# A change to a kernel

A Trainium2 kernel in raw Bass. Each change is traced through the code before it is run; then its result is given, and at the end why.

## The inputs

From the reference program:

~~~python
kernel_name = 'mk_flamingo_gated_d4_seqx_r8_74ab02'
~~~

The reference program's inputs, by name, type and shape:

~~~text
x: float32 [32, 128, 128]
ctx_2048: float32 [32, 128, 256]
itok_Bx1_68_817: int32 [32, 1]
mask_BxS2_fk1: float32 [32, 128]
mask_BxS2_if0: int32 [32, 128]
g_xattn: float32 [4]
g_ffn: float32 [4]
L0_xattn_W_src: float32 [256, 256]
L0_xattn_b_src: float32 [256]
L0_xattn_W_tgt: float32 [128, 128]
L0_xattn_b_tgt: float32 [128]
L0_xattn_W_out: float32 [128, 256]
L0_xattn_b_out: float32 [128]
L0_ffn_W_gate: float32 [128, 8]
L0_ffn_b_gate: float32 [8]
L0_ffn_W1: float32 [8, 128, 128]
L0_ffn_b1: float32 [8, 128]
L0_ffn_W2: float32 [8, 128, 128]
L0_ffn_b2: float32 [8, 128]
L1_xattn_W_in: float32 [128, 128]
L1_xattn_b_in: float32 [128]
L1_xattn_g_res: float32 [128]
L1_xattn_g_init: float32 [256]
L1_ffn_router_w: float32 [128, 16]
L1_ffn_wg_r: float32 [16, 128, 32]
L1_ffn_wu_r: float32 [16, 128, 32]
L1_ffn_wd_r: float32 [16, 32, 128]
L1_ffn_wg_s: float32 [2, 128, 64]
L1_ffn_wu_s: float32 [2, 128, 64]
L1_ffn_wd_s: float32 [2, 64, 128]
L2_xattn_Wq: float32 [128, 1024]
L2_xattn_Wkv: float32 [256, 2048]
L2_xattn_null_kv: float32 [2, 64]
L2_xattn_Wout: float32 [1024, 128]
L2_xattn_ln_scale: float32 [128]
L2_xattn_ln_bias: float32 [128]
L2_ffn_attention_mask: float32 [4, 1, 512, 512]
L2_ffn_position_ids: int32 [4, 512]
L2_ffn_router_w: float32 [128, 1]
L2_ffn_router_b: float32 [1]
L2_ffn_wq: float32 [128, 128]
L2_ffn_wk: float32 [128, 128]
L2_ffn_wv: float32 [128, 128]
L2_ffn_wo: float32 [128, 128]
L2_ffn_w1: float32 [128, 512]
L2_ffn_w2: float32 [512, 128]
L2_ffn_ln1: float32 [128]
L2_ffn_ln2: float32 [128]
L3_xattn_b: float32 [128]
L3_ffn_W_exp: float32 [128, 512]
L3_ffn_b_exp: float32 [512]
L3_ffn_up_weights: float32 [9, 256, 2, 2]
L3_ffn_up_bias: float32 [512]
L3_ffn_down_weights: float32 [9, 256, 2, 2]
L3_ffn_W_con: float32 [512, 128]
L3_ffn_b_con: float32 [128]
L3_ffn_down_bias: float32 [128]
~~~

## The kernel

This version passes the check below. Parts that the changes do not touch are left out, as marked.

~~~python
from contextlib import ExitStack
import concourse.bass as bass
from concourse import mybir
F32 = mybir.dt.float32
BF16 = mybir.dt.bfloat16
I32 = mybir.dt.int32
U32 = mybir.dt.uint32
ALU = mybir.AluOpType
ACT = mybir.ActivationFunctionType
AX = mybir.AxisListType
P = 128
NB = 32
D = 128
DC = 256
G4 = 4
# ... lines 16 to 22 left out
SEL = 16
KEEP = 15
def done(n):
    return n + BASE
def bc(ap, shape):
    return ap.broadcast_to(shape)
def setup_block(nc, K, A):
    with ExitStack() as c:
        def sb(name, shape, dt=F32):
            return c.enter_context(nc.sbuf_tensor(name, shape, dt))
        def sem(name):
            return c.enter_context(nc.semaphore(name))
# ... lines 35 to 125 left out
def ln_statistics(nc, K, v, chain):
# ... lines 127 to 140 left out
class Attention:
    def __init__(self, nc, c, tag, groups, seqs, first, extra, psum_steps, shared=()):
        self.groups, self.seqs, self.tag = groups, seqs, tag
        self.units = seqs * groups
        self.turns = NB // seqs
        self.sched, self.copies_first = [], []
        for i in range(first, first + self.units):
            steps, others = [], []
            for kind, j in (("T", i), ("S", i + 2), ("V", i - 1)):
                unit = j % self.units
# ... lines 151 to 159 left out
        def sem(name):
            return c.enter_context(nc.semaphore(f"{tag}_{name}"))
        self.scores_ready = sem("scores_ready")
        self.max_ready = sem("max_ready")
        self.shifted = sem("shifted")
        self.exp_ready = sem("exp_ready")
        self.turned = sem("turned")
        self.turned_copied = sem("turned_copied")
        self.summed = sem("summed")
        self.recip_ready = sem("recip_ready")
        self.null_ready = sem("null_ready")
        self.weighed = sem("weighed")
        self.normed = sem("normed")
        self.ln_chain = sem("ln_chain")
        self.rstd_ready = sem("rstd_ready")
        self.centred_ready = sem("centred_ready")
        self.xn_ready = sem("xn_ready")
        self.wait_carried = sem("wait_carried")
        self.x_done = sem("x_done")
        self.j_steps = [(ahead, s) for ahead, s in self.sched if s[0] in psum_steps]
        assert len(self.j_steps) % 2 == 0
        self.j_ready = {s: sem(f"ready_{s}") for s in psum_steps}
        self.copied = {s: sem(f"copied_{s}") for s in psum_steps}
        self.shared = shared
    def run(self, engine, step_of, copies_first=False):
        sched = self.copies_first if copies_first else self.sched
        for ahead, step in sched:
# ... lines 187 to 191 left out
        for ahead, step in sched:
            if not ahead:
                step_of(self.turns - 1, step)
    def unit(self, it, k, g):
        return self.units * it + self.groups * k + g
    def j_index(self, kind, k):
        return [s for _, s in self.j_steps].index((kind, k))
    def j_bank(self, kind, k):
        return self.j_index(kind, k) % 2
# ... lines 201 to 214 left out
        return done((2 if kind in self.shared else 1) * n)
def start_counts(engine, sems):
    for s in sems:
        engine.sem_inc(s, BASE)
class Buffers:
    pass
def attn_buffers(nc, c, tag):
    def sb(name, shape, dt=F32):
        return c.enter_context(nc.sbuf_tensor(f"{tag}_{name}", shape, dt))
    B = Buffers()
    B.shift = sb("shift", [P, 2, 4])
    B.exp = sb("exp", [P, 2, 4, P])
    B.expT = sb("expT", [P, 2, 4, P])
    B.max = sb("max", [P, 2, 4])
    B.rec = sb("rec", [P, 2, 4])
    B.null = sb("null", [P, 4, 4])
    B.sum = sb("sum", [P, 2, 4])
    return B
def pe_turn(nc, K, pe, a, B, it, k, g, ready):
    u = a.unit(it, k, g)
    s = (a.groups * k + g) % 2
    pe.wait_ge(ready, done(u + 1))
    pe.wait_ge(a.turned_copied, done(u - 1))
    for h in range(4):
        m = nc.tensor.transpose(K.T[:, s, h * P:(h + 1) * P], B.exp[:, s, h, :], K.w["ident"][:, :])
    m.then_inc(a.turned, 1)
def pe_values(nc, K, pe, a, B, it, k, g, values, width):
    u = a.unit(it, k, g)
    s = (a.groups * k + g) % 2
    pe.wait_ge(a.turned_copied, done(u + 1))
    pe.wait_ge(a.normed, done(u - 1))
    for h in range(4):
        m = nc.tensor.matmul(K.O[:, s, h * width:(h + 1) * width], B.expT[:, s, h, :], values(h),
                             start=True, stop=True)
    m.then_inc(a.summed, 1)
def dve_shift(nc, K, v, a, B, it, k, g, scale, clamp=False):
    u = a.unit(it, k, g)
    s = (a.groups * k + g) % 2
    scores = K.S[:, s, :].rearrange("p (h k) -> p h k", h=4)
    v.wait_ge(a.scores_ready, done(u + 1))
    v.wait_ge(a.exp_ready, done(u - 1))
    nc.vector.tensor_reduce(B.max[:, s, :], scores, AX.X, ALU.max).then_inc(a.max_ready, 1)
    v.wait_ge(a.max_ready, done(u + 1))
    if clamp:
        nc.vector.tensor_scalar(B.shift[:, s, :], B.max[:, s, :], 0.0, -scale, ALU.max, ALU.mult).then_inc(a.shifted, 1)
    else:
        nc.vector.tensor_scalar(B.shift[:, s, :], B.max[:, s, :], -scale, None, ALU.mult).then_inc(a.shifted, 1)
def act_exp(nc, K, act, a, B, it, k, g, scale, null=False):
    u = a.unit(it, k, g)
    s = (a.groups * k + g) % 2
    act.wait_ge(a.shifted, done(u + 1))
    if null:
        act.wait_ge(a.weighed, done(u - 3))
        nc.scalar.activation(B.null[:, g, :], B.shift[:, s, :], ACT.Exp).then_inc(a.null_ready, 1)
    act.wait_ge(a.turned, done(u - 1))
    for h in range(4):
        sums = {"accum_out": B.sum[:, s, h:h + 1]} if null else {}
        m = nc.scalar.activation(B.exp[:, s, h, :], K.S[:, s, h * P:(h + 1) * P], ACT.Exp, bias=B.shift[:, s, h:h + 1],
                                 scale=scale, **sums)
    m.then_inc(a.exp_ready, 1)
def act_copy_turned(nc, K, act, a, B, it, k, g):
    u = a.unit(it, k, g)
    s = (a.groups * k + g) % 2
    act.wait_ge(a.turned, done(u + 1))
    act.wait_ge(a.summed, done(u - 1))
    nc.scalar.copy(B.expT[:, s, :, :], K.T[:, s, :].rearrange("p (h k) -> p h k", h=4)).then_inc(a.turned_copied, 1)
def dve_norm(nc, K, v, a, B, it, k, g, out, width):
    u = a.unit(it, k, g)
    s = (a.groups * k + g) % 2
    o = K.O[:, s, 0:4 * width].rearrange("p (h w) -> p h w", h=4)
    v.wait_ge(a.summed, done(u + 1))
    nc.vector.reciprocal(B.rec[:, s, :].unsqueeze(2), o[:, :, width - 1:width]).then_inc(a.recip_ready, 1)
    v.wait_ge(a.recip_ready, done(u + 1))
    nc.vector.tensor_tensor(out, o[:, :, 0:width - 1], bc(B.rec[:, s, :].unsqueeze(2), [P, 4, width - 1]),
                            ALU.mult).then_inc(a.normed, 1)
def pool_rstd(nc, K, pool, ln_chain, rstd_ready):
    pool.wait_ge(ln_chain, 7)
    for own in (slice(0, G4), slice(G4, NB)):
        nc.gpsimd.tensor_tensor(K.rstd[:, own], K.var[:, own], K.neg_half[:, own], ALU.pow).then_inc(rstd_ready, 1)
def pool_normalise(nc, K, pool, a, xn, turn, k):
    b = a.seqs * turn + k
    own = bass.ds(b, 1)
    if k == 0:
        seqs = bass.ds(b, a.seqs)
        nc.gpsimd.tensor_tensor(K.rstd[:, seqs], K.var[:, seqs], K.neg_half[:, 0:a.seqs], ALU.pow).then_inc(a.rstd_ready, 1)
    pool.wait_ge(a.copied["x"], done(b - 1))
    pool.sem_inc(a.wait_carried, 1)
    nc.gpsimd.tensor_tensor(xn[:, k % 2, :], K.x[:, b, :], bc(K.mean[:, own], [P, D]), ALU.subtract).then_inc(a.centred_ready, 1)
    if k == 0:
        pool.wait_ge(a.rstd_ready, done(turn + 1))
    pool.wait_ge(a.centred_ready, done(b + 1))
    pool.sem_inc(a.wait_carried, 1)
# ... lines 307 to 492 stand in the diff
        turn(2 * pair + 1, 1, False)
    turn(TURNS4 - 2, 0, False)
    turn(TURNS4 - 1, 1, True)
def normalise4(nc, K, v, it, xn, xn_ready, used):
    v.wait_ge(used, done(it))
    for j in range(G4):
        b = 4 * it + j
        n = nc.vector.tensor_scalar(xn[:, j, :], K.x[:, b, :], K.mean[:, bass.ds(b, 1)], K.rstd[:, bass.ds(b, 1)],
                                    ALU.subtract, ALU.mult)
    n.then_inc(xn_ready, 1)
TOP2_STEPS = 5
def top2_buffers(sb, experts):
    return {"value": sb("top_value", [P, G4, 8]), "index": sb("top_index", [P, G4, 8], U32), "place": sb("top_place", [P, G4, 2]),
            "equal": sb("top_equal", [P, G4, 2, experts]), "chosen": sb("top_chosen", [P, G4, experts])}
def top2(nc, K, v, top, score, experts, at, step, carried):
    v.sem_inc(carried, 1)
    for j in range(G4):
        m = nc.vector.max(top["value"][:, j, :], score[:, j, :])
    m.then_inc(step, 1)
    v.wait_ge(step, at(1))
    v.sem_inc(carried, 1)
    for j in range(G4):
        m = nc.vector.max_index(top["index"][:, j, :], top["value"][:, j, :], score[:, j, :])
    m.then_inc(step, 1)
    v.wait_ge(step, at(2))
    nc.vector.tensor_copy(top["place"][:, :, :], top["index"][:, :, 0:2]).then_inc(step, 1)
    v.wait_ge(step, at(3))
    shape = [P, 2, experts]
    for j in range(G4):
        m = nc.vector.tensor_tensor(top["equal"][:, j, :, :], bc(K.w["iota_row"][:, 0:experts].unsqueeze(1), shape),
                                    bc(top["place"][:, j, :].unsqueeze(2), shape), ALU.is_equal)
    m.then_inc(step, 1)
    v.wait_ge(step, at(4))
    nc.vector.tensor_tensor(top["chosen"][:, :, :], top["equal"][:, :, 0, :], top["equal"][:, :, 1, :], ALU.add).then_inc(step, 1)
    v.wait_ge(step, at(5))
def layer0_ffn(nc, K, A):
    E = EXPERTS0
    with ExitStack() as c:
        def sb(name, shape, dt=F32):
            return c.enter_context(nc.sbuf_tensor(f"f0_{name}", shape, dt))
        def sem(name):
            return c.enter_context(nc.semaphore(f"f0_{name}"))
        xn = sb("xn", [P, G4, D])
        xnT = sb("xnT", [P, 2, G4 * P])
        score = sb("score", [P, G4, E])
        top = top2_buffers(sb, E)
# ... lines 539 to 544 left out
        ln_chain = sem("ln_chain")
        rstd_ready = sem("rstd_ready")
        xn_ready = sem("xn_ready")
# ... lines 548 to 555 left out
        bias_ready = sem("bias_ready")
# ... lines 557 to 563 left out
        with nc.Block() as block:
# ... lines 565 to 569 left out
            def _(pool):
                pool_rstd(nc, K, pool, ln_chain, rstd_ready)
                pool.wait_ge(up_loaded, 16)
                pool.wait_ge(K.w_loaded[7], K.w_count[7])
# ... lines 574 to 582 left out
                        m = nc.tensor.transpose(K.T[:, 0, j * P:(j + 1) * P], xn[:, j, :], K.w["ident"][:, :])
# ... lines 584 to 597 left out
                        m = nc.tensor.transpose(K.J[0:E, 1, j * P:(j + 1) * P], weight[:, s, j, :], K.w["ident"][:, :])
# ... lines 599 to 706 left out
                            nc.vector.tensor_tensor(K.hot[:, :, :], bc(K.w["ident"][:, :].unsqueeze(1), [P, NB, P]),
                                                    bc(K.plug[:, :].unsqueeze(2), [P, NB, P]), ALU.mult)
# ... lines 709 to 718 left out
def butterfly(nc, pool, rows, spare, w, fold, transposed):
    R = rows.shape[1]
    n = 0
    for r in range(R):
        src, dst = rows[:, r, :], spare[:, r, :]
        for stage in (reversed(range(9)) if transposed else range(9)):
# ... lines 725 to 738 left out
            src, dst = dst, src
# ... lines 740 to 743 left out
def layer1_attention(nc, K, A):
# ... lines 745 to 748 left out
    with ExitStack() as c:
        def sb(name, shape, dt=F32):
            return c.enter_context(nc.sbuf_tensor(f"l1_{name}", shape, dt))
        def sem(name):
            return c.enter_context(nc.semaphore(f"l1_{name}"))
# ... lines 754 to 766 left out
        ln_chain = sem("ln_chain")
# ... lines 768 to 774 left out
        turned = sem("turned")
        hT_ready = sem("hT_ready")
        sum_ready = sem("sum_ready")
        x_done = sem("x_done")
        with nc.Block() as block:
# ... lines 780 to 837 left out
            def _(pool):
                start_counts(pool, [scales_ready])
                pool.wait_ge(pre, 9)
                with pool.Fori(0, TURNS4) as it:
                    own = bass.ds(G4 * it, G4)
# ... lines 843 to 855 left out
                def turn(it, s, last):
                    if not last:
                        prepare(it + 1, 1 - s)
# ... lines 859 to 873 left out
                        m = nc.tensor.transpose(K.T[:, s, j * P:(j + 1) * P], hn[:, j, :], K.w["ident"][:, :])
# ... lines 875 to 892 left out
def layer1_ffn(nc, K, A):
    E = EXPERTS1
    CH = 5
    with ExitStack() as c:
        def sb(name, shape, dt=F32):
            return c.enter_context(nc.sbuf_tensor(f"f1_{name}", shape, dt))
        def sem(name):
            return c.enter_context(nc.semaphore(f"f1_{name}"))
        xn = sb("xn", [P, G4, D])
        xnT = sb("xnT", [P, 2, G4 * P])
# ... lines 903 to 905 left out
        top = top2_buffers(sb, E)
# ... lines 907 to 914 left out
        ln_chain = sem("ln_chain")
        rstd_ready = sem("rstd_ready")
        xn_ready = sem("xn_ready")
# ... lines 918 to 922 left out
        exp_ready = sem("exp_ready")
# ... lines 924 to 932 left out
        x_done = sem("x_done")
# ... lines 934 to 937 left out
        with nc.Block() as block:
# ... lines 939 to 956 left out
                        m = nc.tensor.transpose(K.J[:, 0, j * P:(j + 1) * P], xn[:, j, :], K.w["ident"][:, :])
# ... lines 958 to 967 left out
                        m = nc.tensor.transpose(K.J[0:E, 0, j * P:(j + 1) * P], comb[:, j, :], K.w["ident"][:, :])
# ... lines 969 to 1007 left out
            def _(act):
# ... lines 1009 to 1018 left out
                def exp(it):
# ... lines 1020 to 1042 left out
            def _(v):
# ... lines 1044 to 1063 left out
                def step(it, n, ins):
# ... lines 1065 to 1115 left out
def layer2_attention(nc, K, A):
    H, HD, NT = 16, 64, 8
    UNITS = 2 * NB
    HALF = NT // 2
    scale = float(HD) ** -0.5
    with ExitStack() as c:
        def sb(name, shape, dt=F32):
            return c.enter_context(nc.sbuf_tensor(f"l2_{name}", shape, dt))
        def sem(name):
            return c.enter_context(nc.semaphore(f"l2_{name}"))
        ctxT = sb("ctxT", [P, 4, 2, P])
        xn = sb("xn", [P, 2, D])
        xnT = sb("xnT", [P, 2, P])
        qT = sb("qT", [P, 2, NT, P])
        kT = sb("kT", [P, 2, NT, P])
        vals = sb("vals", [P, 2, NT, P])
        exp = sb("exp", [P, 2, NT, P + 1])
        expT = sb("expT", [P, NT, P])
        attnT = sb("attnT", [P, 2, NT, P])
        top = sb("top", [P, 2, NT])
        rec = sb("rec", [P, 2, NT])
        xb = sb("xb", [P, 2, D])
# ... lines 1138 to 1145 left out
        ctx_loaded = [sem(f"ctx_loaded{k}") for k in range(4)]
        prepared = sem("prepared")
        ln_chain = sem("ln_chain")
        rstd_ready = sem("rstd_ready")
        xn_ready = sem("xn_ready")
        x_turned = sem("x_turned")
        xT_copied = sem("xT_copied")
        k_ready = sem("k_ready")
        k_copied = sem("k_copied")
        q_ready = sem("q_ready")
        q_copied = sem("q_copied")
        v_ready = sem("v_ready")
        v_copied = sem("v_copied")
        scores_ready = sem("scores_ready")
        max_ready = sem("max_ready")
        clamped = sem("clamped")
        shifted = sem("shifted")
        exp_ready = sem("exp_ready")
        sum_ready = sem("sum_ready")
        recip_ready = sem("recip_ready")
        weighed = sem("weighed")
        turned = sem("turned")
        turned_copied = sem("turned_copied")
        summed = sem("summed")
        attn_copied = sem("attn_copied")
        o_ready = sem("o_ready")
# ... lines 1172 to 1174 left out
        xb_ready = sem("xb_ready")
        x_done = sem("x_done")
# ... lines 1177 to 1212 left out
                def turn_x(b):
                    pe.wait_ge(xn_ready, b + 1)
                    pe.wait_ge(k_copied, 2 * b + 2)
                    nc.tensor.transpose(K.J[:, 1, 0:P], xn[:, b % 2, :], ident[:, :]).then_inc(x_turned, 1)
# ... lines 1217 to 1236 left out
                def turn(b, i):
                    u = 2 * b + i
                    pe.wait_ge(weighed, u + 1)
                    need(pe, turned_copied, u)
                    for n in range(NT):
                        m = nc.tensor.transpose(K.T[:, n // HALF, (n % HALF) * P:(n % HALF + 1) * P], exp[:, u % 2, n, 0:P], ident[:, :])
                    m.then_inc(turned, 1)
# ... lines 1244 to 1374 left out
                def copy_keys(b, i):
                    act.wait_ge(k_ready, 2 * b + i + 1)
                    nc.scalar.activation(kT[:, b % 2, HALF * i:HALF * i + HALF, :], tiles(K.J[:, i, :]), ACT.Identity,
                                         bias=neg_nullk[:, 0:1]).then_inc(k_copied, 1)
                def copy_x(b):
                    act.wait_ge(x_turned, b + 1)
                    nc.scalar.copy(xnT[:, b % 2, :], K.J[:, 1, 0:P]).then_inc(xT_copied, 1)
                def copy_query(b, i):
                    act.wait_ge(q_ready, 2 * b + i + 1)
                    nc.scalar.copy(qT[:, b % 2, HALF * i:HALF * i + HALF, :], tiles(K.J[:, 1, :])).then_inc(q_copied, 1)
                def exponent(b, i):
                    u = 2 * b + i
                    act.wait_ge(shifted, u + 1)
                    nc.scalar.activation(exp[:, u % 2, :, :], exp[:, u % 2, :, :], ACT.Exp, scale=scale).then_inc(exp_ready, 1)
                def copy_turned(b, i):
                    act.wait_ge(turned, 2 * b + i + 1)
                    nc.scalar.copy(expT[:, :, :], K.T[:, :, :].rearrange("p a (h k) -> p (a h) k", k=P)).then_inc(turned_copied, 1)
# ... lines 1392 to 1425 left out
                def rstd(own):
                    nc.gpsimd.tensor_tensor(K.rstd[:, own], K.var[:, own], K.neg_half[:, own], ALU.pow).then_inc(rstd_ready, 1)
                def normalise(b):
                    pool.wait_ge(rstd_ready, 1 if b < G4 else 2)
                    need(pool, x_turned, b - 1)
                    nc.gpsimd.tensor_scalar(xn[:, b % 2, :], K.x[:, b, :], K.mean[:, b:b + 1], K.rstd[:, b:b + 1],
                                            ALU.subtract, ALU.mult).then_inc(xn_ready, 1)
# ... lines 1433 to 1443 left out
                def residual(b):
                    need(pool, x_done, b - 1)
                    nc.gpsimd.tensor_tensor(xb[:, b % 2, :], K.x[:, b, :], gbias[:, :], ALU.add).then_inc(xb_ready, 1)
# ... lines 1447 to 1464 left out
def layer2_ffn(nc, K, A):
    NG, GB = 4, 8
    H, HD = 16, 8
    W = HD + 1
# ... lines 1469 to 1474 left out
    with ExitStack() as c:
        def sb(name, shape, dt=F32):
            return c.enter_context(nc.sbuf_tensor(f"f2_{name}", shape, dt))
        def sem(name):
            return c.enter_context(nc.semaphore(f"f2_{name}"))
        xn = sb("xn", [P, NB, D])
        big = sb("big", [P, NB, P])
        big2 = sb("big2", [P, NB, P])
        kz = big2[:, :, :].rearrange("p (s h) t -> p s h t", s=2)
# ... lines 1484 to 1487 left out
        top = sb("top", [NB, SEL])
# ... lines 1489 to 1496 left out
        turns = sb("turns", [P, 4, 4])
# ... lines 1498 to 1512 left out
        qT = sb("qT", [P, NG, P])
        kT = sb("kT", [P, NG, P])
        vx = sb("vx", [P, NG, H, W])
# ... lines 1516 to 1521 left out
        ln_chain = sem("ln_chain")
# ... lines 1523 to 1537 left out
        x_done = sem("x_done")
# ... lines 1539 to 1548 left out
        B = attn_buffers(nc, c, "f2a")
# ... lines 1550 to 1570 left out
                nc.tensor.transpose(K.S[0:NB, 0, 0:P], wr[:, :], K.w["ident"][:, :]).then_inc(event["router_turned"], 1)
# ... lines 1572 to 1588 left out
                    nc.tensor.transpose(K.T[:, 0, g * P:(g + 1) * P], xsT[:, g, :], K.w["ident"][:, :])
                for g in range(NG):
                    m = nc.tensor.transpose(K.T[:, 1, g * RC:(g + 1) * RC], tabT[0:RC, g, :], K.w["ident"][0:RC, 0:RC])
# ... lines 1592 to 1604 left out
                    m = nc.tensor.transpose(K.J[:, 0, g * P:(g + 1) * P], rope[:, g, 0:H, :], K.w["ident"][:, :])
                m.then_inc(event["q_turned"], 1)
                for g in range(NG):
                    m = nc.tensor.transpose(K.T[:, 0, g * P:(g + 1) * P], rope[:, g, H:2 * H, :], K.w["ident"][:, :])
# ... lines 1609 to 1625 left out
                    m = nc.tensor.transpose(K.J[:, 0, g * P:(g + 1) * P], attn[:, g, :], K.w["ident"][:, :])
# ... lines 1627 to 1635 left out
                        m = nc.tensor.transpose(K.T[:, t % 2, j * P:(j + 1) * P], big[:, G4 * t + j, :], K.w["ident"][:, :])
# ... lines 1637 to 1639 left out
                    m = nc.tensor.transpose(K.J[:, 0, g * P:(g + 1) * P], sq[:, g, :], K.w["ident"][:, :])
# ... lines 1641 to 1700 left out
                nc.gpsimd.tensor_tensor(K.rstd[:, :], K.var[:, :], K.neg_half[:, :], ALU.pow).then_inc(event["rstd"], 1)
# ... lines 1702 to 1848 left out
def need(engine, sem, n):
    if n > 0:
        engine.wait_ge(sem, n)
def layer3_attention(nc, K, A):
    H, HD = 16, 8
    UNITS = 2 * NB
    C = 32
    with ExitStack() as c:
        def sb(name, shape, dt=F32):
            return c.enter_context(nc.sbuf_tensor(f"l3_{name}", shape, dt))
        def sem(name):
            return c.enter_context(nc.semaphore(f"l3_{name}"))
        kT = sb("kT", [P, 4, P])
        kz = sb("kz", [P, 2, 4, P])
        head4 = sb("head4", [P, 4])
        vx = sb("vx", [P, 2, H, C])
        xn = sb("xn", [P, 2, D])
        qT = sb("qT", [P, 2, P])
        top = sb("top", [P, 2, 8])
        exp = sb("exp", [P, 2, 8, P])
        expT = sb("expT", [P, 2, 8, P])
        sums = sb("sums", [P, 4, P])
        rec = sb("rec", [P, 2, H])
        upd = sb("upd", [P, 2, D])
        ln_chain = sem("ln_chain")
        rstd_ready = sem("rstd_ready")
        keys_loaded = [sem(f"keys_loaded{k}") for k in range(4)]
        constants_set = sem("constants_set")
        keys_ready = sem("keys_ready")
        values_ready = sem("values_ready")
        xn_ready = sem("xn_ready")
        xn_turned = sem("xn_turned")
        query_ready = sem("query_ready")
        scores_ready = sem("scores_ready")
        max_ready = sem("max_ready")
        shifted = sem("shifted")
        exp_ready = sem("exp_ready")
# ... lines 1886 to 1907 left out
                def turn_x(b):
                    pe.wait_ge(xn_ready, b + 1)
                    need(pe, normed, b - 3)
                    nc.tensor.transpose(K.O[:, 1, 0:P], xn[:, b % 2, :], ident[:, :]).then_inc(xn_turned, 1)
# ... lines 1912 to 1926 left out
                def turn(u):
                    pe.wait_ge(exp_ready, u + 1)
                    need(pe, turned_copied, u)
                    for i in range(8):
                        m = nc.tensor.transpose(K.T[:, i // 4, (i % 4) * P:(i % 4 + 1) * P], exp[:, u % 2, i, :], ident[:, :])
                    m.then_inc(turned, 1)
# ... lines 1933 to 1992 left out
                def statistics(b):
                    v.wait_ge(x_done, b + 1)
                    nc.vector.bn_stats(K.st6[:, b, :], K.x[:, b, :])
# ... lines 1996 to 2009 left out
                def copy_query(b):
                    act.wait_ge(xn_turned, b + 1)
                    need(act, scores_ready, 2 * (b - 1))
                    nc.scalar.mul(qT[:, b % 2, :], K.O[:, 1, 0:P], float(HD) ** -0.5).then_inc(query_ready, 1)
                def exponent(u):
                    act.wait_ge(shifted, u + 1)
                    nc.scalar.activation(exp[:, u % 2, :, :], exp[:, u % 2, :, :], ACT.Exp).then_inc(exp_ready, 1)
                def copy_turned(u):
                    act.wait_ge(turned, u + 1)
                    need(act, summed, u - 1)
                    nc.scalar.copy(expT[:, u % 2, :, :], K.T[:, :, :].rearrange("p a (h k) -> p (a h) k", k=P)).then_inc(turned_copied, 1)
# ... lines 2021 to 2039 left out
                def normalise(b):
                    pool.wait_ge(rstd_ready, 1 if b < G4 else 2)
                    need(pool, xn_turned, b - 1)
                    nc.gpsimd.tensor_scalar(xn[:, b % 2, :], K.x[:, b, :], K.mean[:, b:b + 1], K.rstd[:, b:b + 1],
                                            ALU.subtract, ALU.mult).then_inc(xn_ready, 1)
                def keys(b):
                    pool.wait_ge(keys_loaded[b % 4], 16 * (b // 4) + 16)
                    need(pool, scores_ready, 2 * (b - 1))
                    nc.gpsimd.tensor_tensor(kz[:, b % 2, :, :], bc(kT[:, b % 4, :].unsqueeze(1), [P, 4, P]),
                                            bc(head4[:, :].unsqueeze(2), [P, 4, P]), ALU.mult).then_inc(keys_ready, 1)
# ... lines 2050 to 2074 left out
        def sb(name, shape, dt=F32):
            return c.enter_context(nc.sbuf_tensor(f"f3_{name}", shape, dt))
        def sem(name):
            return c.enter_context(nc.semaphore(f"f3_{name}"))
# ... lines 2079 to 2253 left out
def program(nc, A, out):
    with ExitStack() as c:
        def sb(name, shape, dt=F32):
            return c.enter_context(nc.sbuf_tensor(name, shape, dt))
        def ps(name):
            return c.enter_context(nc.psum_tensor(name, [P, 2, 512], F32))
        def sem(name):
            return c.enter_context(nc.semaphore(name))
# ... lines 2262 to 2279 left out
        weights.update({name: early.enter_context(nc.sbuf_tensor("w_" + name, shapes[name], F32)) for name in shapes
# ... lines 2281 to 2389 left out
~~~

## The check

Each version is built for the chip and then run in the instruction-level simulator with its race detector on. The run must end, and the outputs must be finite and agree with the reference within bounds. A version can fail by a data race, a semaphore race, a deadlock, NaN or inf, wrong values, a read of memory that it has not written, or a refusal by the build. The simulator fills memory that was never written with NaN and refuses most reads of bytes that still belong to an earlier tile. The race detector takes semaphore waits and drains, with what follows from them, as order. Queue order serves between TensorE's matmuls and transposes, except in the row-tile case below; on another engine it does not order a compute instruction's write after an earlier compute instruction's read, whatever the distance. It also counts as data races, when nothing orders them, two engines on one PSUM bank and 32-partition quadrant, reads included; two matmuls from different row tiles of one tiling mode into one bank and quadrant; and two Pool instructions in which different Q7 cores both read or both write the same 16 partitions, the cores being counted from each operand's start partition. A wait on an engine's compute instruction covers its earlier compute instructions. Most reads of SBUF or PSUM bytes last written under another tensor's name are refused, padding included.

## Change 1, to the kernel above

~~~diff
--- before.py
+++ after.py
@@ -307,186 +307,300 @@
     nc.gpsimd.tensor_tensor(xn[:, k % 2, :], xn[:, k % 2, :], bc(K.rstd[:, own], [P, D]), ALU.mult).then_inc(a.xn_ready, 1)
 def layer0_attention(nc, K, A):
     H, HD = 8, 16
-    W = HD + 1
+    HALF = H // 2
+    C = 32
+    scale = float(HD) ** -0.5
     with ExitStack() as c:
         def sb(name, shape, dt=F32):
             return c.enter_context(nc.sbuf_tensor(f"l0_{name}", shape, dt))
         def sem(name):
             return c.enter_context(nc.semaphore(f"l0_{name}"))
-        extra = (("u", 3), ("v", -1), ("k", -5), ("q", -3), ("o", 4), ("x", -4))
-        a = Attention(nc, c, "l0", 2, 4, 3, extra, ("k", "v", "x", "q", "u", "o"))
-        B = attn_buffers(nc, c, "l0")
         ctxT = sb("ctxT", [P, 4, 2, P])
         mask_bc = sb("mask_bc", [P, NB, P])
-        mask_col = sb("mask_col", [P, NB])
+        neg_rows = sb("neg_rows", [P, NB * P], BF16)
+        head4 = sb("head4", [P, HALF])
+        w_pad = sb("w_pad", [P, 2, D])
+        b_v = sb("b_v", [P, 1])
+        b_v_all = sb("b_v_all", [P, P])
+        gate_bias = sb("gate_bias", [P, D])
         xn = sb("xn", [P, 2, D])
         xnT = sb("xnT", [P, 4, P])
         qT = sb("qT", [P, 2, P])
         kT = sb("kT", [P, 2, P])
-        kz = sb("kz", [P, 2, H, P])
-        vx = sb("vx", [P, 2, H, W])
-        upd = sb("upd", [P, 2, D])
-        updT = sb("updT", [P, 2, D])
+        kz = sb("kz", [P, 2, HALF, P])
+        vx = sb("vx", [P, 3, H, C])
+        top = sb("top", [P, 2, H])
+        exp = sb("exp", [P, 2, H, P])
+        expT = sb("expT", [P, H, P])
+        rec = sb("rec", [P, 2 * P])
+        updT = sb("updT", [P, 2, 2, P])
+        xb = sb("xb", [P, 2, D])
         ctx_loaded = [sem(f"ctx_loaded{k}") for k in range(4)]
-        neg_row = sb("neg_row", [1, NB * P], BF16)
-        mask_loaded = sem("mask_loaded")
+        mask_loaded = [sem(f"mask_loaded{i}") for i in range(4)]
+        cleared = sem("cleared")
         neg_moved = sem("neg_moved")
+        w_pad_loaded = sem("w_pad_loaded")
+        b_v_loaded = sem("b_v_loaded")
+        constants_set = sem("constants_set")
+        bias_summed = sem("bias_summed")
+        bias_ready = sem("bias_ready")
+        ln_chain = sem("ln_chain")
+        rstd_ready = sem("rstd_ready")
+        xn_ready = sem("xn_ready")
+        x_turned = sem("x_turned")
+        xT_copied = sem("xT_copied")
+        k_ready = sem("k_ready")
+        k_copied = sem("k_copied")
         keys_ready = sem("keys_ready")
-        ones_set = sem("ones_set")
+        v_ready = sem("v_ready")
+        v_copied = sem("v_copied")
+        q_ready = sem("q_ready")
+        q_copied = sem("q_copied")
+        scores_ready = sem("scores_ready")
+        max_ready = sem("max_ready")
+        shifted = sem("shifted")
+        exp_ready = sem("exp_ready")
+        turned = sem("turned")
+        turned_copied = sem("turned_copied")
+        summed = sem("summed")
+        recip_ready = sem("recip_ready")
+        upd_ready = sem("upd_ready")
+        o_ready = sem("o_ready")
+        xb_ready = sem("xb_ready")
+        x_done = sem("x_done")
         with nc.Block() as block:
             @block.sync
             def _(sp):
+                context = A["ctxT"].rearrange("b (c p) t -> p b c t", p=P)
+                def load_context(b):
+                    need(sp, v_ready, b - 3)
+                    sp.dma_start(ctxT[:, b % 4, :, :], context[:, b, :, :]).then_inc(ctx_loaded[b % 4], 16)
+                sp.dma_start(b_v[:, :], A["b_srcv"].rearrange("o p -> p o")).then_inc(b_v_loaded, 16)
+                load_context(0)
                 mv = A["mask_BxS2_fk1"].rearrange("(o b) k -> o b k", o=1)
-                sp.dma_start(mask_bc[:, :, :], bc(mv, [P, NB, P])).then_inc(mask_loaded, 16)
-                sp.dma_start(mask_col[:, :], A["maskT"]).then_inc(mask_loaded, 16)
-                sp.dma_start(neg_row[0:1, :].rearrange("o (b k) -> o b k", b=NB), K.neg32[:, :]).then_inc(neg_moved, 16)
-                context = A["ctxT"].rearrange("b (c p) t -> p b c t", p=P)
+                for i in range(4):
+                    own = slice(8 * i, 8 * i + 8)
+                    sp.dma_start(mask_bc[:, own, :], bc(mv[:, own, :], [P, 8, P])).then_inc(mask_loaded[i], 16)
+                sp.wait_ge(cleared, 2)
+                for e in range(2):
+                    sp.dma_start(neg_rows[64 * e:64 * e + 1, :].rearrange("o (b k) -> o b k", b=NB), K.neg32[:, :]).then_inc(neg_moved, 16)
+                for h in range(H):
+                    g, j = divmod(h, 4)
+                    sp.dma_start(w_pad[C * j:C * j + HD, g, :], A["w_out0T"][D + HD * h:D + HD * h + HD, :]).then_inc(w_pad_loaded, 16)
                 for turn in range(TURNS4):
                     for b in range(4 * turn, 4 * turn + 4):
-                        sp.wait_ge(a.copied["v"], done(b - 3))
-                        sp.dma_start(ctxT[:, b % 4, :, :], context[:, b, :, :]).then_inc(ctx_loaded[b % 4], 16)
+                        if b > 0:
+                            load_context(b)
                     if turn + 1 < len(WEIGHTS):
                         K.load_weights(sp, turn + 1)
                     own = slice(G4 * turn, G4 * turn + G4)
                     sp.dma_start(K.ctx[:, own, :], A["ctx_2048"].rearrange("b p f -> p b f")[:, own, :]).then_inc(K.ctx_loaded, 16)
             @block.tensor
             def _(pe):
-                start_counts(pe, [a.scores_ready, a.turned, a.summed, *a.j_ready.values()])
+                ident = K.w["ident"]
                 pe.wait_ge(K.w_loaded[0], K.w_count[0])
-                pe.wait_ge(neg_moved, 16)
-                def step_of(it, step):
-                    kind, k = step[0], step[1]
-                    b = 4 * it + k
-                    if kind in a.copied:
-                        a.wait_bank(pe, it, kind, k)
-                        J = K.J[:, a.j_bank(kind, k), 0:P]
-                    if kind == "k":
-                        pe.wait_ge(ctx_loaded[k], 16 * it + 16)
-                        for j in range(2):
-                            m = nc.tensor.matmul(J, K.w["w_src"][:, j, 0:D], ctxT[:, k, j, :], start=(j == 0), stop=(j == 1))
-                    elif kind == "v":
-                        for j in range(2):
-                            nc.tensor.matmul(J, ctxT[:, k, j, :], K.w["w_src"][:, j, D:2 * D], start=(j == 0), stop=False)
-                        m = nc.tensor.matmul(J, K.ones_row[0:1, :], K.w["b_srcv"][0:1, :], start=False, stop=True)
-                    elif kind == "x":
-                        pe.wait_ge(a.xn_ready, done(b + 1))
-                        m = nc.tensor.transpose(J, xn[:, k % 2, :], K.w["ident"][:, :])
-                    elif kind == "q":
-                        pe.wait_ge(a.copied["x"], done(4 * it + k + 1))
-                        m = nc.tensor.matmul(J, K.w["w_tgt"][:, :], xnT[:, k, :], start=True, stop=True)
-                    elif kind == "u":
-                        pe.wait_ge(a.normed, done(a.unit(it, k, 1) + 1))
-                        m = nc.tensor.transpose(J, upd[:, k % 2, :], K.w["ident"][:, :])
-                    elif kind == "o":
-                        pe.wait_ge(a.copied["u"], done(4 * it + k + 1))
-                        nc.tensor.matmul(J, xnT[:, k, :], K.w["w_out0"][:, 0, :], start=True, stop=False)
-                        nc.tensor.matmul(J, K.ones_row[0:1, :], K.w["b_out0"][0:1, :], start=False, stop=False)
-                        m = nc.tensor.matmul(J, updT[:, k % 2, :], K.w["w_out0"][:, 1, :], start=False, stop=True)
-                    elif kind == "S":
-                        g = step[2]
-                        u = a.unit(it, k, g)
-                        s = (2 * k + g) % 2
-                        if g == 0:
-                            pe.wait_ge(a.copied["q"], done(4 * it + k + 1))
-                            pe.wait_ge(keys_ready, done(4 * it + k + 1))
-                        pe.wait_ge(a.exp_ready, done(u - 1))
-                        neg = bc(neg_row[0:1, bass.ds((4 * it + k) * P, P)].unsqueeze(1), [1, 4, P])
-                        nc.tensor.matmul(K.S[:, s, :], qT[:, k % 2, :], kz[:, k % 2, 4 * g:4 * g + 4, :],
-                                         start=True, stop=False)
-                        nc.tensor.matmul(K.S[:, s, :], K.ones_bf[0:1, :], neg, start=False, stop=True)\
-                            .then_inc(a.scores_ready, 1)
-                    elif kind == "T":
-                        pe_turn(nc, K, pe, a, B, it, k, step[2], a.exp_ready)
-                    elif kind == "V":
-                        g = step[2]
-                        if g == 0:
-                            pe.wait_ge(a.copied["v"], done(4 * it + k + 1))
-                        pe_values(nc, K, pe, a, B, it, k, g, lambda h: vx[:, k % 2, 4 * g + h, :], W)
-                    if kind in a.copied:
-                        m.then_inc(a.j_ready[kind], 1)
-                a.run(pe, step_of)
+                def turn_x(b):
+                    pe.wait_ge(xn_ready, b + 1)
+                    need(pe, v_copied, b)
+                    need(pe, x_done, b - 3)
+                    nc.tensor.transpose(K.J[:, 0, 0:P], xn[:, b % 2, :], ident[:, :]).then_inc(x_turned, 1)
+                def keys(b):
+                    pe.wait_ge(ctx_loaded[b % 4], 16 * (b // 4) + 16)
+                    need(pe, q_copied, b)
+                    for j in range(2):
+                        m = nc.tensor.matmul(K.J[:, 1, 0:P], K.w["w_src"][:, j, 0:D], ctxT[:, b % 4, j, :], start=(j == 0), stop=(j == 1))
+                    m.then_inc(k_ready, 1)
+                def values(b):
+                    pe.wait_ge(xT_copied, b + 1)
+                    for j in range(2):
+                        m = nc.tensor.matmul(K.J[:, 0, 0:P], ctxT[:, b % 4, j, :], K.w["w_src"][:, j, D:2 * D], start=(j == 0), stop=(j == 1))
+                    m.then_inc(v_ready, 1)
+                def query(b):
+                    pe.wait_ge(xT_copied, b + 1)
+                    pe.wait_ge(k_copied, b + 1)
+                    nc.tensor.matmul(K.J[:, 1, 0:P], K.w["w_tgt"][:, :], xnT[:, b % 4, :], start=True, stop=True).then_inc(q_ready, 1)
+                def score(b):
+                    pe.wait_ge(q_copied, b + 1)
+                    pe.wait_ge(keys_ready, b + 1)
+                    need(pe, shifted, b)
+                    for e in range(2):
+                        own = slice(64 * e, 64 * e + 64)
+                        nc.tensor.matmul(K.S[:, e, :], qT[own, b % 2, :], kz[own, b % 2, :, :], start=True, stop=False)
+                    for e in range(2):
+                        own = slice(64 * e, 64 * e + 64)
+                        neg = bc(neg_rows[own, b * P:(b + 1) * P].unsqueeze(1), [64, HALF, P])
+                        m = nc.tensor.matmul(K.S[:, e, :], K.ones_bf[own, :], neg, start=False, stop=True)
+                    m.then_inc(scores_ready, 1)
+                def turn(b):
+                    pe.wait_ge(exp_ready, b + 1)
+                    need(pe, turned_copied, b)
+                    for h in range(H):
+                        m = nc.tensor.transpose(K.T[:, h // 4, (h % 4) * P:(h % 4 + 1) * P], exp[:, b % 2, h, :], ident[:, :])
+                    m.then_inc(turned, 1)
+                def attend(b):
+                    pe.wait_ge(turned_copied, b + 1)
+                    pe.wait_ge(v_copied, b + 1)
+                    need(pe, upd_ready, b - 1)
+                    for h in range(H):
+                        g, j = divmod(h, 4)
+                        nc.tensor.matmul(K.O[C * j:C * j + C, b % 2, g * P:(g + 1) * P], vx[:, b % 3, h, :], expT[:, h, :],
+                                         start=True, stop=True)
+                    for h in range(H):
+                        g, j = divmod(h, 4)
+                        m = nc.tensor.matmul(K.O[C * j:C * j + C, b % 2, 2 * P + g * P:2 * P + (g + 1) * P], K.ones_f[:, 0:C],
+                                             expT[:, h, :], start=True, stop=True)
+                    m.then_inc(summed, 1)
+                def project(b):
+                    pe.wait_ge(upd_ready, b + 1)
+                    pe.wait_ge(v_copied, min(b + 4, NB))
+                    need(pe, x_done, b)
+                    nc.tensor.matmul(K.J[:, 0, 0:P], xnT[:, b % 4, :], K.w["w_out0"][:, 0, :], start=True, stop=False)
+                    for g in range(2):
+                        m = nc.tensor.matmul(K.J[:, 0, 0:P], updT[:, b % 2, g, :], w_pad[:, g, :], start=False, stop=(g == 1))
+                    m.then_inc(o_ready, 1)
+                pe.wait_ge(constants_set, 3)
+                nc.tensor.matmul(K.O[:, 0, 0:P], b_v_all[:, :], K.w["w_out0"][:, 1, :], start=True, stop=False)
+                nc.tensor.matmul(K.O[:, 0, 0:P], K.ones_row[0:1, :], K.w["b_out0"][0:1, :], start=False, stop=True).then_inc(bias_summed, 1)
+                turn_x(0)
+                keys(0)
+                values(0)
+                query(0)
+                pe.wait_ge(neg_moved, 32)
+                pe.wait_ge(bias_ready, 1)
+                for b in range(NB + 2):
+                    if b < NB:
+                        score(b)
+                    if b + 1 < NB:
+                        turn_x(b + 1)
+                        keys(b + 1)
+                        values(b + 1)
+                    if 0 < b <= NB:
+                        turn(b - 1)
+                    if b + 1 < NB:
+                        query(b + 1)
+                    if b == 2:
+                        pe.wait_ge(w_pad_loaded, 16 * H)
+                    if b > 1:
+                        project(b - 2)
+                    if 0 < b <= NB:
+                        attend(b - 1)
             @block.vector
             def _(v):
-                start_counts(v, [a.max_ready, a.shifted, a.recip_ready, a.normed, a.x_done,
-                                 a.copied["k"], a.copied["q"], a.copied["o"]])
-                nc.vector.memset(vx[:, :, :, HD:W], 1.0).then_inc(ones_set, 1)
-                ln_statistics(nc, K, v, a.ln_chain)
+                nc.vector.memset(neg_rows[:, :], 0.0).then_inc(cleared, 1)
+                nc.vector.memset(w_pad[:, :, :], 0.0).then_inc(cleared, 1)
+                ln_statistics(nc, K, v, ln_chain)
+                nc.vector.memset(vx[:, :, :, HD:C], 0.0).then_inc(constants_set, 1)
                 v.wait_ge(K.w_loaded[0], K.w_count[0])
-                v.wait_ge(mask_loaded, 32)
+                nc.vector.tensor_reduce(head4[:, :], K.w["head16"][:, :].rearrange("p (e l) -> p l e", e=2), AX.X, ALU.add)\
+                    .then_inc(constants_set, 1)
+                v.wait_ge(b_v_loaded, 16)
+                nc.vector.tensor_scalar(b_v_all[:, :], K.ones_f[:, :], b_v[:, 0:1], None, ALU.mult).then_inc(constants_set, 1)
                 v.wait_ge(K.gates_ready, 1)
-                def step_of(it, step):
-                    kind, k = step[0], step[1]
-                    b = 4 * it + k
-                    if kind in ("k", "q"):
-                        v.wait_ge(a.j_ready[kind], done(b + 1))
-                        if kind == "k":
-                            v.wait_ge(keys_ready, done(b - 1))
-                        else:
-                            v.wait_ge(a.scores_ready, done(a.unit(it, k, 1) + 1 - 4))
-                        dst, bias = (kT, K.w["b_srck"]) if kind == "k" else (qT, K.w["b_tgt"])
-                        nc.vector.scalar_tensor_tensor(
-                            out=dst[:, k % 2, :], in0=K.J[:, a.j_bank(kind, k), 0:P], scalar=bias[:, 0:1],
-                            in1=mask_bc[:, b, :], op0=ALU.add, op1=ALU.mult).then_inc(a.copied[kind], 1)
-                    elif kind == "S":
-                        dve_shift(nc, K, v, a, B, it, k, step[2], float(HD) ** -0.5)
-                    elif kind == "V":
-                        g = step[2]
-                        if g == 0:
-                            v.wait_ge(a.copied["u"], done(b - 1))
-                        dve_norm(nc, K, v, a, B, it, k, g,
-                                 upd[:, k % 2, 64 * g:64 * g + 64].rearrange("p (h d) -> p h d", h=4), W)
-                    elif kind == "o":
-                        v.wait_ge(a.j_ready[kind], done(b + 1))
-                        nc.vector.scalar_tensor_tensor(
-                            out=K.x[:, b, :], in0=K.J[:, a.j_bank(kind, k), 0:P], scalar=K.tg[:, 0:1],
-                            in1=K.x[:, b, :], op0=ALU.mult, op1=ALU.add).then_inc(a.copied["o"], 1)
-                        v.wait_ge(a.copied["o"], done(b + 1))
-                        nc.vector.bn_stats(K.st6[:, b, :], K.x[:, b, :])
-                a.run(v, step_of)
+                v.wait_ge(bias_summed, 1)
+                nc.vector.tensor_scalar(gate_bias[:, :], K.O[:, 0, 0:P], K.tg[:, 0:1], None, ALU.mult).then_inc(bias_ready, 1)
+                grid = K.S[:, :, :].rearrange("p a (h k) -> p (a h) k", k=P)
+                def copy_query(b):
+                    if b % 8 == 0:
+                        v.wait_ge(mask_loaded[b // 8], 16)
+                    v.wait_ge(q_ready, b + 1)
+                    nc.vector.scalar_tensor_tensor(out=qT[:, b % 2, :], in0=K.J[:, 1, 0:P], scalar=K.w["b_tgt"][:, 0:1],
+                                                   in1=mask_bc[:, b, :], op0=ALU.add, op1=ALU.mult).then_inc(q_copied, 1)
+                def shift(b):
+                    s = b % 2
+                    v.wait_ge(scores_ready, b + 1)
+                    nc.vector.tensor_reduce(top[:, s, :], grid, AX.X, ALU.max).then_inc(max_ready, 1)
+                    v.wait_ge(max_ready, b + 1)
+                    nc.vector.tensor_tensor(exp[:, s, :, :], grid, bc(top[:, s, :].unsqueeze(2), [P, H, P]), ALU.subtract)\
+                        .then_inc(shifted, 1)
+                def divide(b):
+                    v.wait_ge(summed, b + 1)
+                    nc.vector.reciprocal(rec[:, :], K.O[:, b % 2, 2 * P:4 * P]).then_inc(recip_ready, 1)
+                    v.wait_ge(recip_ready, b + 1)
+                    nc.vector.tensor_tensor(updT[:, b % 2, :, :].rearrange("p g t -> p (g t)"), K.O[:, b % 2, 0:2 * P], rec[:, :], ALU.mult)\
+                        .then_inc(upd_ready, 1)
+                def finish(b):
+                    v.wait_ge(o_ready, b + 1)
+                    v.wait_ge(xb_ready, b + 1)
+                    nc.vector.scalar_tensor_tensor(out=K.x[:, b, :], in0=K.J[:, 0, 0:P], scalar=K.tg[:, 0:1], in1=xb[:, b % 2, :],
+                                                   op0=ALU.mult, op1=ALU.add).then_inc(x_done, 1)
+                def statistics(b):
+                    v.wait_ge(x_done, b + 1)
+                    nc.vector.bn_stats(K.st6[:, b, :], K.x[:, b, :])
+                copy_query(0)
+                for b in range(NB + 2):
+                    if b < NB:
+                        shift(b)
+                    if b + 1 < NB:
+                        copy_query(b + 1)
+                    if b > 1:
+                        finish(b - 2)
+                    if 0 < b <= NB:
+                        divide(b - 1)
+                    if b > 1:
+                        statistics(b - 2)
             @block.scalar
             def _(act):
-                start_counts(act, [a.exp_ready, a.turned_copied, a.copied["x"], a.copied["v"], a.copied["u"]])
-                act.wait_ge(mask_loaded, 32)
-                act.wait_ge(ones_set, 1)
-                def step_of(it, step):
-                    kind, k = step[0], step[1]
-                    b = 4 * it + k
-                    if kind in ("x", "u"):
-                        act.wait_ge(a.j_ready[kind], done(b + 1))
-                        act.wait_ge(a.copied["o"], done(b - 3 if kind == "x" else b - 1))
-                        nc.scalar.copy(xnT[:, k, :] if kind == "x" else updT[:, k % 2, :], K.J[:, a.j_bank(kind, k), 0:P])\
-                            .then_inc(a.copied[kind], 1)
-                    elif kind == "v":
-                        act.wait_ge(a.j_ready[kind], done(b + 1))
-                        act.wait_ge(a.summed, done(a.unit(it, k, 1) + 1 - 4))
-                        nc.scalar.mul(vx[:, k % 2, :, 0:HD], K.J[:, a.j_bank(kind, k), 0:P].rearrange("p (h d) -> p h d", h=H),
-                                      mask_col[:, bass.ds(b, 1)]).then_inc(a.copied["v"], 1)
-                    elif kind == "S":
-                        act_exp(nc, K, act, a, B, it, k, step[2], float(HD) ** -0.5)
-                    elif kind == "T":
-                        act_copy_turned(nc, K, act, a, B, it, k, step[2])
-                a.run(act, step_of, copies_first=True)
+                act.wait_ge(constants_set, 1)
+                def copy_x(b):
+                    act.wait_ge(x_turned, b + 1)
+                    nc.scalar.copy(xnT[:, b % 4, :], K.J[:, 0, 0:P]).then_inc(xT_copied, 1)
+                def copy_keys(b):
+                    act.wait_ge(k_ready, b + 1)
+                    need(act, keys_ready, b - 1)
+                    nc.scalar.activation(kT[:, b % 2, :], K.J[:, 1, 0:P], ACT.Identity, bias=K.w["b_srck"][:, 0:1]).then_inc(k_copied, 1)
+                def copy_values(b):
+                    act.wait_ge(v_ready, b + 1)
+                    nc.scalar.copy(vx[:, b % 3, :, 0:HD], K.J[:, 0, 0:P].rearrange("p (h d) -> p h d", h=H)).then_inc(v_copied, 1)
+                def exponent(b):
+                    act.wait_ge(shifted, b + 1)
+                    nc.scalar.activation(exp[:, b % 2, :, :], exp[:, b % 2, :, :], ACT.Exp, scale=scale).then_inc(exp_ready, 1)
+                def copy_turned(b):
+                    act.wait_ge(turned, b + 1)
+                    nc.scalar.copy(expT[:, :, :], K.T[:, :, :].rearrange("p a (h k) -> p (a h) k", k=P)).then_inc(turned_copied, 1)
+                for b in range(NB + 1):
+                    if b == 0:
+                        copy_x(0)
+                        copy_keys(0)
+                        copy_values(0)
+                    else:
+                        exponent(b - 1)
+                    if b + 1 < NB:
+                        copy_x(b + 1)
+                        copy_keys(b + 1)
+                        copy_values(b + 1)
+                    if b > 0:
+                        copy_turned(b - 1)
             @block.gpsimd
             def _(pool):
-                start_counts(pool, [keys_ready, a.rstd_ready, a.centred_ready, a.xn_ready])
-                pool.wait_ge(a.ln_chain, 7)
-                pool.wait_ge(K.w_loaded[0], K.w_count[0])
-                pool_normalise(nc, K, pool, a, xn, 0, 0)
-                def keys_and_rows(it, k):
-                    b = 4 * it + k
-                    pool.wait_ge(a.copied["k"], done(b + 1))
-                    pool.wait_ge(a.scores_ready, done(2 * b - 2))
-                    nc.gpsimd.tensor_tensor(kz[:, k % 2, :, :], bc(kT[:, k % 2, :].unsqueeze(1), [P, H, P]),
-                                            bc(K.w["head16"][:, :].unsqueeze(2), [P, H, P]), ALU.mult).then_inc(keys_ready, 1)
-                    if k < 3:
-                        pool_normalise(nc, K, pool, a, xn, it, k + 1)
-                    elif not isinstance(it, int):
-                        pool_normalise(nc, K, pool, a, xn, it + 1, 0)
-                with pool.Fori(0, a.turns - 1) as it:
-                    for k in range(4):
-                        keys_and_rows(it, k)
-                for k in range(4):
-                    keys_and_rows(a.turns - 1, k)
+                pool.wait_ge(ln_chain, 7)
+                def rstd(own):
+                    nc.gpsimd.tensor_tensor(K.rstd[:, own], K.var[:, own], K.neg_half[:, own], ALU.pow).then_inc(rstd_ready, 1)
+                def normalise(b):
+                    pool.wait_ge(rstd_ready, 1 if b < G4 else 2)
+                    need(pool, x_turned, b - 1)
+                    nc.gpsimd.tensor_scalar(xn[:, b % 2, :], K.x[:, b, :], K.mean[:, b:b + 1], K.rstd[:, b:b + 1],
+                                            ALU.subtract, ALU.mult).then_inc(xn_ready, 1)
+                def mask_keys(b):
+                    pool.wait_ge(k_copied, b + 1)
+                    need(pool, scores_ready, b - 1)
+                    nc.gpsimd.tensor_tensor(kz[:, b % 2, :, :], bc(kT[:, b % 2, :].unsqueeze(1), [P, HALF, P]),
+                                            bc(head4[:, :].unsqueeze(2), [P, HALF, P]), ALU.mult).then_inc(keys_ready, 1)
+                def residual(b):
+                    need(pool, x_done, b - 1)
+                    nc.gpsimd.tensor_tensor(xb[:, b % 2, :], K.x[:, b, :], gate_bias[:, :], ALU.add).then_inc(xb_ready, 1)
+                rstd(slice(0, G4))
+                normalise(0)
+                normalise(1)
+                pool.wait_ge(constants_set, 2)
+                mask_keys(0)
+                rstd(slice(G4, NB))
+                pool.wait_ge(bias_ready, 1)
+                for b in range(NB):
+                    if b + 1 < NB:
+                        if b > 0:
+                            normalise(b + 1)
+                        mask_keys(b + 1)
+                    residual(b)
 def run_turns(engine, turn):
     with engine.Fori(0, TURNS4 // 2 - 1) as pair:
         turn(2 * pair, 0, False)
~~~

### Trace

1. Hunks, in order.
- Names: `W` goes; `HALF=4`, `C=32`, `scale` arrive. The `Attention` object, `B`, `mask_col`, `upd` and `neg_row` go. `neg_rows`, `head4`, `w_pad`, `b_v`, `b_v_all`, `gate_bias`, `vx[P,3,8,32]`, `top`, `exp`, single `expT`, `rec`, two-slot `updT` and `xb` come.
- Semaphores: absolute counts, no `BASE`.
- SP: context ring of 4, mask in 4 pieces, two neg rows, 8 `w_pad` DMAs.
- PE: J0 for turn_x/values/project, J1 for keys/query, S0/S1 by row half, T both banks, O bank `b%2` by column tiles.
- DVE: shift, copy_query, finish, divide, statistics.
- ACT: copies and exponent. Pool: rstd, normalise, mask_keys, residual.

2. SP. `load_context(b)` has `need(sp, v_ready, b - 3)`. For b=4, v_ready 1 means values(0) has read slot 0; for b=31, v_ready 28 covers values(27). PE's wait `16 * (b // 4) + 16` is satisfied before the next DMA on that semaphore is issued, so one DMA is in flight per semaphore. `neg_moved` is awaited at 32 = 2·16 and `w_pad_loaded` at 128 = 8·16, both full totals. Both destinations are cleared first: `sp.wait_ge(cleared, 2)`. Rows of `neg_rows` other than 0 and 64 hold the memset's zeros, and PE is ordered after them through `neg_moved`. The `w_pad` rows 32j+16..32j+31 are zeros likewise.

3. J0. At trip b, turn_x(b+1) waits v_copied b+1 and x_done b-2. The last project before it is project(b-3) in trip b-1, whose reader finish(b-3) gives x_done b-2. values(b+1) follows `xT_copied` b+2. project(b-2) waits v_copied min(b+2,32), which is copy_values(b+1). With b=2: project(0) waits v_copied 4−2+2=4, and values(3) precedes it in the same trip. With b=33: project(31) waits v_copied 32 and x_done 31. ACT and DVE never read J0 at once, since copy_x follows a turn_x that followed finish.

4. J1. keys(b+1) waits q_copied b+1, so copy_query(b) has read. query(b+1) waits k_copied b+2, so copy_keys(b+1) has read. Each reader waits its own ready count. Closed.

5. S and row tiles. For e=0 rows 0–63 write bank S0; for e=1 rows 64–127 write bank S1. Could two row tiles meet in one bank? The neg matmul of each e uses the same `own` and bank as its score matmul, so no. The next score waits `shifted` b, after the subtract that reads both banks. The increment sits on the last matmul only; the Trainium skill's tensor engine page says matmuls complete in program order, so it covers the other half. `ones_bf[own, :]` needs 128 partitions; its allocation is left out.

6. O. attend(b) writes quadrants 32j of bank `b%2`, columns 0–255 for values and 256–511 for sums: 512 fp32, exactly a bank. Each matmul is a closed start/stop group. Does a later `start=True` damage earlier columns? The skill's PSUM page says only bits are cleared, not data, and nothing accumulates later. Reuse waits upd_ready b-1, i.e. divide(b-2). The bias product uses O0 first; `pe.wait_ge(bias_ready, 1)` precedes all attends.

7. SBUF rings.
- exp slot: shift(b) overwrites what turn(b-2) read; scores_ready b+1 comes from score(b), behind turn(b-2) on PE (trip b-1).
- expT, single: copy_turned(b) waits turned b+1; turn(b) is in trip b+1, attend(b-1) in trip b. Covered.
- vx of 3: copy_values(b) waits v_ready b+1 (trip b-1); attend(b-3) was in trip b-2.
- xnT of 4: copy_x(b) follows turn_x(b), trip b-1; project(b-4) was trip b-2.
- qT: q_ready b+1 is after score(b-1). kT: keys_ready b-1. kz: scores_ready b-1. xn: x_turned b-1.
- updT: divide(b) waits attend(b), trip b+1; project(b-2) was trip b.

8. `rec` is single. Divide(b)'s reciprocal overwrites what divide(b-1)'s multiply read, on DVE, where queue order is not enough. Attend(b) itself only waits upd_ready b-1. Is upd_ready b ordered? PE trip b+1 runs project(b-1) first, with `pe.wait_ge(upd_ready, b + 1)` for its own b, giving upd_ready b; summed b+1 comes after it. For divide(1): project(0) in trip 2 waits upd_ready 1 before attend(1). For divide(31): project(30) in trip 32. Ordered every time.

9. x and xb. finish(b) waits xb_ready b+1; that Pool instruction is behind normalise(b), so K.x[b] has no pending reader. residual(b) waits x_done b-1, so finish(b-2) released the slot. st6 is rewritten after x_done, which covers ln_statistics' reads.

10. Deadlock. Middle trip b=10: score(10) needs copy_query(10), issued in DVE trip 9, and mask_keys(10) in Pool trip 9. Pool trip 9 sits after residual(8), which needs x_done 7 = finish(6) in DVE trip 8, fed by project(6) in PE trip 8. No edge points forward. turn(9) needs exponent(9), ACT trip 10, needing shift(9). query(11) needs copy_keys(11), ACT trip 10, before copy_turned(9), which attend(9) needs later. project(8) needs divide(8), DVE trip 9. In DVE trip 10 the order copy_query(11), finish(8), divide(9) matches PE's query, project, attend. Start: PE waits constants_set 3, whose DVE producers wait only DMAs and DVE's own `ln_chain`; bias_summed then bias_ready follow.

11. Values. head4[p,l] sums head16 over e, giving head(p) mod 4 = l, so half e yields heads 4e+l; S column order h=4e+l matches turn and attend. w_pad places w_out rows 16h+d at 32j+d, group g, with h=4g+j. The ones matmul gives the sum on all 32 rows, so the division matches `updT`. The value bias leaves the softmax because weights sum to 1; gate_bias = tg(b_v·W + b_out), and finish adds tg·J. That agrees with the old formula.

12. Does dropping the mask on keys and values change results? A masked key still gets the neg row before exp, so its weight is about 0. Queries keep `mask_bc`. An all-masked row, or a non-binary mask, would differ; `setup_inputs` and neg32's construction are left out.

13. Legality. Shift and divide have one PSUM input each. Pool touches SBUF only. The vx memset and copies are disjoint. Semaphores go from about 37 to 39. SBUF grows by about 5.6 KiB net; the total cannot be formed. The source `A["w_out0T"]` is defined in left-out lines.

14. Weighing. No printed line yields a fault. The riskiest new access is the single `rec` overwrite, closed by `pe.wait_ge(upd_ready, b + 1)` in project ahead of attend. Residual risks are unseen: mask content, ones_bf's height and SBUF room. The forecast is that the check is met.

Verdict before the run: it passes the check (chance of passing: 82 in 100).

### Result

The version passed the check. It also gave the right result on a Trainium2 chip.

## Why change 1 passed

A near version failed with a data race:

~~~text
PsumBankConflict: PSUM bank conflict (core 0): PE WRITE(J) and the earlier Activation READ(J) both use PSUM bank 6, partitions 0-31, and nothing orders them: the earlier instruction is Activation instruction #13 and engine PE is only synchronized with Activation instructions through #12.
Prior Instruction I-2613 : ACT TensorCopy wait:S[l0_v_ready]>=1 out=[dt.float32@l0_vx_set:[[768, 128], [32, 8], [1, 16]]] in=[dt.float32@J_set:[[1024, 128], [1, 128]]]  update:S[l0_v_copied]++1
[cut]
~~~

From that version to this one:

~~~diff
--- before.py
+++ after.py
@@ -402,4 +402,5 @@
                 def turn_x(b):
                     pe.wait_ge(xn_ready, b + 1)
+                    need(pe, v_copied, b)
                     need(pe, x_done, b - 3)
                     nc.tensor.transpose(K.J[:, 0, 0:P], xn[:, b % 2, :], ident[:, :]).then_inc(x_turned, 1)
~~~

The easiest place to break is bank J0, which `turn_x`, `values` and `project` share while ACT and DVE read it.

In the passing version `turn_x(b)` has `need(pe, v_copied, b)`, so `copy_values(b - 1)` has read `K.J[:, 0, 0:P]` before the transpose overwrites it. `need(pe, x_done, b - 3)` is no wait at all for b = 1 to 3. From b = 4 on, `project(b - 4)` has already waited v_copied b on PE, and before b = 3 `attend(0)` has waited turned_copied 1, whose `copy_turned(0)` comes after `copy_values(2)` on ACT, so the new line matters for b = 1 and 2.

The near version lacks the `v_copied` line. Its message prints the reader: a `TensorCopy` waiting `S[l0_v_ready]>=1`, which is `copy_values(0)`. The PE writer is `turn_x(1)`, the next PE write of J0 after `values(0)`. By then PE has passed `pe.wait_ge(k_copied, b + 1)` in `query(0)`. That covers `copy_keys(0)`, the ACT instruction just ahead, and fits "only synchronized with Activation instructions through #12". Nothing covers #13.

The rule is the checker's: two engines on one PSUM bank and quadrant need an order. The Trainium skill's PSUM page calls the same overlap a hardware collision. The near version on a chip is not run.

J0's other users keep their own waits: `pe.wait_ge(xT_copied, b + 1)` in `values`, and `v_copied` with `x_done` in `project`.

The trace in hindsight. The forecast was right. Step 3 decided it: it states that `turn_x(b+1)` waits v_copied b+1, the very count that the near version lacks. It does not show that no other wait would serve. Step 14 ranks `rec` as riskiest; its ordering in step 8 recounts correctly.

Step 13 is false at "about 5.6 KiB net": the buffers that differ go from 28032 to 33876 bytes per partition, 5844 more, about 5.7 KiB. Its semaphore counts, 37 and 39, are right.

Step 10's "wait only DMAs" rests on the left-out body of `ln_statistics`. Steps 5, 12 and 13 left open the height of `ones_bf`, the mask's content, SBUF room and `w_out0T`; the passing run settles these for the tested inputs.

To carry over. When several PE steps take turns in one PSUM bank, list every reader on another engine since the bank's last write and find the wait that covers each before the next PE write. A wait on one reader, such as `k_copied` here, need not cover the later copy.
